# A change to a kernel

A Trainium2 kernel in raw Bass. Each change is traced through the code before it is run; then its result is given, and at the end why.

## The kernel

This version passes the check below. Parts that the changes do not touch are left out, as marked.

~~~python
import numpy as np
import concourse.bass as bass
from concourse import mybir
from contextlib import ExitStack
F32 = mybir.dt.float32
F32R = mybir.dt.float32r
I32 = mybir.dt.int32
ALU = mybir.AluOpType
ACT = mybir.ActivationFunctionType
AX = mybir.AxisListType
EPS = 1e-5
TOPK = 3
def count(chunk, per, plus=0):
    k, r = chunk
    return k * (2 * per) + (r * per + plus)
def count_slot(chunk, per):
    k, r = chunk
    return k * per + ((r // 2 + 1) * per)
def held(eng, name, value):
    if isinstance(value, int):
        return value
    reg = eng.alloc_register(name)
    eng.reg_mov(reg, value)
    return reg
def before(chunk, n=1):
    return (chunk[0], chunk[1] - n)
def after(chunk):
    return (chunk[0], chunk[1] + 1)
def gated_moe_block(nc, x, itok, ctx_w, g_xattn, g_ffn, router_W, router_b, sW1, sb1, sW2, sb2,
                    eW1, eb1, eW2, eb2, out):
    NB, S, D = x.shape
    NMAT = ctx_w.shape[0]
    E = router_W.shape[1]
    NE = E + 1
    Q = 4
    TI = 4
    CS = Q * TI
    C = CS * NB
    NCHUNK = S // CS
    P = 128
    H = sW1.shape[1]
    assert D == P and H == P and NB == 32 and NCHUNK % 2 == 0
# ... lines 43 to 54 stand in the diff
    with ctx:
        def sb(name, shape, dt=F32):
            return ctx.enter_context(nc.sbuf_tensor(name, shape, dt))
        def ps(name, shape):
            return ctx.enter_context(nc.psum_tensor(name, shape, F32))
        def sem(name):
            return ctx.enter_context(nc.semaphore(name))
        scratch = nc.dram_tensor("gates_scratch", (NCHUNK, E, C), F32, kind="Internal").ap()
        ident = sb("ident", [P, P])
        ctxT = sb("ctxT", [P, NMAT, P])
        W1h, W1l = sb("W1h", [P, NE, H], F32R), sb("W1l", [P, NE, H], F32R)
        W2h, W2l = sb("W2h", [P, NE, D], F32R), sb("W2l", [P, NE, D], F32R)
        W2n = sb("W2n", [P, NE, D])
        rWh, rWl = sb("rWh", [P, NE], F32R), sb("rWl", [P, NE], F32R)
        rW = sb("rW", [P, NE])
        rb = sb("rb", [P, E])
        idx_raw, idx_neg, idx = sb("idx_raw", [1, S], I32), sb("idx_neg", [1, S], I32), sb("idx", [1, S], I32)
# ... lines 72 to 88 stand in the diff
        pr = sb("pr", [P, TI, EW])
        rest = sb("rest", [P, TI, EW])
        top = sb("top", [P, TI, 8])
        cw = sb("cw", [P, TI, NE])
        cwT = [sb(f"cwT{p}", [NE, C]) for p in range(2)]
        cwB = [sb(f"cwB{p}", [P, E, C]) for p in range(2)]
        t = [sb(f"t{n}", [P, C]) for n in range(NT)]
        th = [sb(f"th{n}", [P, C], F32R) for n in range(NT)]
        tl = [sb(f"tl{n}", [P, C], F32R) for n in range(NT)]
        ysb = sb("ysb", [P, C])
# ... lines 99 to 104 stand in the diff
        tp = ps("tp", [P, C])
        att = ps("att", [P, C])
        misc = ps("misc", [P, C])
# ... lines 108 to 129 stand in the diff
            ("logits", "logits_biased", "logit_max", "logits_shifted", "exps", "exp_sum", "exp_sum_inv",
             "probs", "top8", "top3", "top_removed", "gates"))
        s_t3, s_cwT = sem("gates_transposed"), sem("gatesT_copied")
        s_z, s_a, s_hi, s_loP, s_loD, s_h2 = (sem(n) for n in
            ("z_done", "t_ready", "t_hi", "t_lo_pool", "t_lo_vector", "y_added"))
        s_y, s_ys, s_t4, s_fin = (sem(n) for n in ("y_done", "y_copied", "y_transposed", "out_ready"))
        block = ctx.enter_context(nc.Block())
# ... lines 137 to 158 stand in the diff
                      .then_inc(s_wg[r % 2], 16)
            def spread_gates(c):
                k, r = c
                used = held(sp, f"used{r}", count(before(c, 1), NE)) if r >= 2 else 0
                written = held(sp, f"written{r}", count(c, 16, 16))
                sp.wait_ge(s_cwT, count(c, 1, 1))
                sp.dma_start(scratch[bass.ds(k * 2 + r, 1), :, :].rearrange("a e c -> (a e) c"),
                             cwT[r % 2][0:E, :]).then_inc(s_scr, 16)
# ... lines 167 to 174 stand in the diff
                    sp.dma_start(cwB[r % 2][:, es[0]:es[-1] + 1, :].rearrange("p e c -> p (e c)"),
                                 src.partition_broadcast(P)).then_inc(s_cwb[r % 2][g], 16)
            def store(c):
                k, r = c
                sp.wait_ge(s_fin, count(c, 1, 1))
                for q in range(Q):
                    rows = out[:, bass.ds(k * (2 * CS) + (r * CS + TI * q), TI), :]
                    sp.dma_start(rows.rearrange("b i d -> b (i d)"),
# ... lines 183 to 215 stand in the diff
            store((INNER, 1))
            for p in range(2):
                sp.wait_ge(s_out[p], 16 * Q * (NCHUNK // 2))
        @block.gpsimd
        def _(pool):
            pool.memset(ident[:, :], 0.0).then_inc(s_ident, 1)
            pool.wait_ge(s_ident, 1)
            pool.affine_select(out=ident[:, :], in_=ident[:, :], compare_op=ALU.not_equal, fill=1.0,
                               base=0, pattern=[[-1, P]], channel_multiplier=1).then_inc(s_ident, 1)
            pool.memset(cw[:, :, E:NE], 1.0).then_inc(s_fill, 1)
# ... lines 226 to 249 stand in the diff
                    pool.wait_ge(s_hi, count(c, NE, u + 1))
                    if c[1] > 0 or u >= NT:
                        pool.wait_ge(s_h2, count(c, NE, u + 1 - NT))
                    pool.tensor_tensor(tl[n][:, :], t[n][:, :], th[n][:, :].bitcast(F32),
                                       ALU.subtract).then_inc(s_loP, 1)
            experts((0, 0))
            with pool.Fori(0, INNER) as k:
                for r in (1, 2):
                    experts((k, r))
            experts((INNER, 1), False)
        @block.tensor
        def _(pe):
            def product(ps_out, wh, wl, xh, xl, start, stop, inc=None):
                nc.tensor.matmul(ps_out, wh, xh, start=start, stop=False)
                nc.tensor.matmul(ps_out, wh, xl, start=False, stop=False)
                return nc.tensor.matmul(ps_out, wl, xh, start=False, stop=stop)
# ... lines 266 to 278 stand in the diff
                    for q in range(Q):
                        mm = nc.tensor.matmul(att[32 * q:32 * q + 32, i * D:(i + 1) * D],
                                              xnT[:, i, 32 * q:32 * q + 32], Wg[c[1] % 2][:, TI * q + i, :],
# ... lines 282 to 288 stand in the diff
            def router(c):
                p = c[1] % 2
                pe.wait_ge(s_x2h, count(c, 1, 1))
                pe.wait_ge(s_x2l, count(c, 1, 1))
                if c[1] == 0:
                    pe.wait_ge(s_wrest, 2)
                if c[1] > 1:
                    pe.wait_ge(s_fin, count(before(c), 1))
                for i in range(TI):
                    sl = slice(i * P, (i + 1) * P)
                    mm = product(misc[:, i * NE:(i + 1) * NE], x2h[p][:, sl], x2l[p][:, sl],
                                 rWh[:, :], rWl[:, :], True, True)
                mm.then_inc(s_lg, 1)
            def transpose_gates(c):
                pe.wait_ge(s_cw, count(c, 1, 1))
                for i in range(TI):
                    mm = nc.tensor.transpose(tp[0:NE, i * P:(i + 1) * P], cw[:, i, :], ident[:, :])
                mm.then_inc(s_t3, 1)
            def first(c, u):
# ... lines 308 to 310 left out
                if c[1] > 0 or u >= NZ:
                    pe.wait_ge(s_a, count(c, NE, u + 1 - NZ))
                product(z[u % NZ][:, :], W1h[:, u, :], W1l[:, u, :], x2h[p][:, :], x2l[p][:, :],
                        True, True).then_inc(s_z, 1)
            def second(c, u):
# ... lines 316 to 319 left out
                if u in POOL_LO:
                    pe.wait_ge(s_loP, lo_count(c, u, POOL_LO))
                else:
                    pe.wait_ge(s_loD, lo_count(c, u, DVE_LO))
                product(y[:, :], W2h[:, u, :], W2l[:, u, :], th[n][:, :], tl[n][:, :],
                        u == 0, False).then_inc(s_h2, 1)
            def finish_y(c):
                nc.tensor.matmul(y[:, :], offrows[:, :], cwT[c[1] % 2][:, :], start=False, stop=True)\
                  .then_inc(s_y, 1)
            def transpose_y(c, logits_of):
                pe.wait_ge(s_ys, count(c, 1, 1))
                pe.wait_ge(s_lb, count(logits_of, 1, 1))
                for i in range(TI):
                    mm = nc.tensor.transpose(misc[:, i * P:(i + 1) * P], ysb[:, i * P:(i + 1) * P], ident[:, :])
# ... lines 334 to 367 stand in the diff
                        second(before(c), NE + u - LAG)
# ... lines 369 to 385 stand in the diff
                for r in (1, 2):
                    experts((k, r), True)
            experts((INNER, 1), False)
            for u in range(NE - LAG, NE):
                second((INNER, 1), u)
            finish_y((INNER, 1))
            transpose_y((INNER, 1), (INNER, 1))
        @block.scalar
        def _(act):
# ... lines 395 to 397 left out
            act.dma_start(b1rows[E:NE, :], sb1.rearrange("(a n) -> a n", a=1)).then_inc(s_bias, 16)
            act.dma_start(b2rows[0:E, :], eb2).then_inc(s_bias, 16)
# ... lines 400 to 405 stand in the diff
                    act.wait_ge(s_att, count(c, 1))
                nc.scalar.activation(xnT[:, :, :].rearrange("p i t -> p (i t)"), tp[:, :], ACT.Copy).then_inc(s_e1, 1)
            def hi_x2(c):
                act.wait_ge(s_t2, count(c, 1, 1))
                if c[1] > 1:
                    act.wait_ge(s_z, count(before(c), NE))
                nc.scalar.activation(x2h[c[1] % 2][:, :], tp[:, :], ACT.Copy).then_inc(s_x2h, 1)
# ... lines 413 to 416 left out
            def copy_gates(c):
                act.wait_ge(s_t3, count(c, 1, 1))
                if c[1] > 1:
                    act.wait_ge(s_y, count(before(c), 1))
                    act.wait_ge(s_scr, count(before(c), 16))
                nc.scalar.activation(cwT[c[1] % 2][:, :], tp[0:NE, :], ACT.Copy).then_inc(s_cwT, 1)
            def copy_y(c):
                act.wait_ge(s_y, count(c, 1, 1))
                if c[1] > 0:
                    act.wait_ge(s_t4, count(c, 1))
                nc.scalar.activation(ysb[:, :], y[:, :], ACT.Copy).then_inc(s_ys, 1)
# ... lines 428 to 466 stand in the diff
                    experts((k, r), True)
            experts((INNER, 1), False)
# ... lines 469 to 510 stand in the diff
                nc.vector.tensor_tensor(x2l[p][:, :], tp[:, :], x2h[p][:, :].bitcast(F32),
                                        ALU.subtract).then_inc(s_x2l, 1)
            def over_experts(a):
                return a[:, :].unsqueeze(2).to_broadcast([P, TI, E])
            def shift_logits(c):
                dve.wait_ge(s_lg, count(c, 1, 1))
                if c[1] > 0:
                    dve.wait_ge(s_exp, count(c, 1))
                nc.vector.tensor_tensor(lg[:, :, :], misc[:, 0:TI * NE].rearrange("p (i e) -> p i e", i=TI)[:, :, 0:E],
                                        rb[:, :].unsqueeze(1).to_broadcast([P, TI, E]), ALU.add).then_inc(s_lb, 1)
                dve.wait_ge(s_lb, count(c, 1, 1))
                nc.vector.reduce_max(mx[:, :], lg[:, :, :], AX.X).then_inc(s_mx, 1)
                dve.wait_ge(s_mx, count(c, 1, 1))
                nc.vector.tensor_tensor(lg[:, :, :], lg[:, :, :], over_experts(mx), ALU.subtract).then_inc(s_sub, 1)
            def choose(c):
                dve.wait_ge(s_exp, count(c, 1, 1))
                nc.vector.reduce_sum(sm[:, :], ex[:, :, :], AX.X).then_inc(s_sm, 1)
                dve.wait_ge(s_sm, count(c, 1, 1))
                nc.vector.reciprocal(rs[:, :], sm[:, :]).then_inc(s_rc, 1)
                dve.wait_ge(s_rc, count(c, 1, 1))
                nc.vector.tensor_tensor(pr[:, :, 0:E], ex[:, :, :], over_experts(rs), ALU.mult).then_inc(s_pr, 1)
                dve.wait_ge(s_fill, 2)
                dve.wait_ge(s_pr, count(c, 1, 1))
                for i in range(TI):
                    last = nc.vector.max(top[:, i, :], pr[:, i, 0:E])
                last.then_inc(s_top, 1)
                dve.wait_ge(s_top, count(c, 1, 1))
                nc.vector.memset(top[:, :, TOPK:8], -1.0).then_inc(s_low, 1)
                dve.wait_ge(s_fill, 2)
                dve.wait_ge(s_low, count(c, 1, 1))
                for i in range(TI):
                    last = nc.vector.match_replace(rest[:, i, :], top[:, i, :], pr[:, i, :], 0.0)
                last.then_inc(s_mr, 1)
                dve.wait_ge(s_mr, count(c, 1, 1))
                if c[1] > 0:
                    dve.wait_ge(s_t3, count(c, 1))
                nc.vector.tensor_tensor(cw[:, :, 0:E], pr[:, :, 0:E], rest[:, :, 0:E], ALU.subtract).then_inc(s_cw, 1)
            def add_y(c):
                k, r = c
                p = r % 2
                dve.wait_ge(s_t4, count(c, 1, 1))
# ... lines 552 to 559 stand in the diff
                dve.wait_ge(s_z, count(c, NE, u + 1))
                if r > 0 or u >= NT:
                    v = (u - NT) % NE
                    of = c if u >= NT else before(c)
                    dve.wait_ge(s_hi, count(c, NE, u + 1 - NT))
                    if v in POOL_LO:
                        dve.wait_ge(s_loP, lo_count(of, v, POOL_LO))
                    else:
                        dve.wait_ge(s_loD, lo_count(of, v, DVE_LO))
                if u == 0:
                    nc.vector.tensor_scalar(t[n][:, :], z[u % NZ][:, :], nb1T[:, 0:1], None, ALU.max).then_inc(s_a, 1)
                    return
                for g, es in enumerate(GROUP):
                    if es[0] == u - 1:
                        dve.wait_ge(s_cwb[r % 2][g], count_slot(c, 16))
                nc.vector.scalar_tensor_tensor(t[n][:, :], z[u % NZ][:, :], nb1T[:, u:u + 1],
                                               cwB[r % 2][:, u - 1, :], ALU.max, ALU.mult).then_inc(s_a, 1)
            def low(c, u):
# ... lines 578 to 580 left out
                    dve.wait_ge(s_h2, count(c, NE, u + 1 - NT))
                nc.vector.tensor_tensor(tl[n][:, :], t[n][:, :], th[n][:, :].bitcast(F32),
# ... lines 583 to 605 stand in the diff
            nc.vector.tensor_scalar(idx_neg[:, :], idx_raw[:, :], 0.0, float(NMAT), ALU.is_lt, ALU.mult).then_inc(s_idv, 1)
            dve.wait_ge(s_idv, 1)
# ... lines 608 to 614 stand in the diff
            nc.vector.tensor_copy(rWh[:, :], rW[:, :]).then_inc(s_wrest, 1)
            dve.wait_ge(s_wrest, 1)
            nc.vector.tensor_tensor(rWl[:, :], rW[:, :], rWh[:, :].bitcast(F32), ALU.subtract).then_inc(s_wrest, 1)
            dve.wait_ge(s_b1T, 1)
            nc.vector.tensor_copy(b1T[:, :], misc[:, 0:NE]).then_inc(s_b1c, 1)
# ... lines 620 to 635 stand in the diff
                    experts((k, r), True)
            experts((INNER, 1), False)
            add_y((INNER, 1))
_INS = ['x', 'itok_S_0_31', 'ctx_1024', 'g_xattn', 'g_ffn', 'L0_ffn_router_W', 'L0_ffn_router_b', 'L0_ffn_sW1',
        'L0_ffn_sb1', 'L0_ffn_sW2', 'L0_ffn_sb2', 'L0_ffn_eW1', 'L0_ffn_eb1', 'L0_ffn_eW2', 'L0_ffn_eb2']
def kernel(**inputs):
# ... lines 642 to 647 left out
    for name in _INS:
        a = _np.ascontiguousarray(inputs[name])
        arrays[f"in_{name}"] = a
        args.append(nc.dram_tensor(f"in_{name}", a.shape, _mybir.dt.from_np(a.dtype), kind="ExternalInput").ap())
    x = arrays["in_x"]
    out = nc.dram_tensor("out_dram", x.shape, _mybir.dt.from_np(x.dtype), kind="ExternalOutput").ap()
# ... lines 654 to 656 left out
~~~

## The check

Each version is built for the chip and then run in the instruction-level simulator with its race detector on. The run must end, and the outputs must be finite and agree with the reference within bounds. A version can fail by a data race, a semaphore race, a deadlock, NaN or inf, wrong values, a read of memory that it has not written, or a refusal by the build. The simulator fills memory that was never written with NaN and refuses most reads of bytes that still belong to an earlier tile.

## Change 1, to the kernel above

~~~diff
--- before.py
+++ after.py
@@ -43,12 +43,16 @@
     NZ = 4
     NT = 4
     LAG = 3
+    P_T1, P_CR, P_TY, P_T2, P_RT, P_T3 = 1, 3, 4, 9, 10, 13
+    A_N1, A_XT, A_YC, A_N2, A_H2, A_EX, A_CG = 0, 2, 2, 7, 9, 10, 12
+    V_AX, V_AY, V_S2, V_NM, V_LO, V_SH, V_CH = 4, 5, 5, 7, 9, 10, 11
+    P_RS = 6
     CG = 4
     GROUP = [range(0, 3), range(3, 7), range(7, 11), range(11, 15)]
     PADK = TOPK + 5
     EW = E + 5
-    POOL_LO = [u for u in range(NE) if u % 3 != 1]
-    DVE_LO = [u for u in range(NE) if u % 3 == 1]
+    DVE_LO = [1, 6, 10, 15]
+    POOL_LO = [u for u in range(NE) if u not in DVE_LO]
     def lo_count(chunk, u, mine):
         return count(chunk, len(mine), len([v for v in mine if v <= u]))
     ctx = ExitStack()
@@ -72,17 +76,19 @@
         gates_in, tg = sb("gates_in", [P, 2]), sb("tg", [P, 2])
         b1rows, b2rows, offrows = sb("b1rows", [NE, H]), sb("b2rows", [NE, D]), sb("offrows", [NE, D])
         b1T, nb1T, offT = sb("b1T", [P, NE]), sb("nb1T", [P, NE]), sb("offT", [P, NE])
-        xin = [sb(f"xin{p}", [P, TI, D]) for p in range(2)]
-        x1 = [sb(f"x1_{p}", [P, TI, D]) for p in range(2)]
+        NTILE = NCHUNK * TI
+        xs = sb("xs", [P, NTILE, D])
         xn = sb("xn", [P, TI, D])
         xn2 = sb("xn2", [P, TI, D])
         xnT = sb("xnT", [P, TI, P])
         Wg = [sb(f"Wg{p}", [P, CS, P]) for p in range(2)]
         x2h = [sb(f"x2h{p}", [P, C], F32R) for p in range(2)]
         x2l = [sb(f"x2l{p}", [P, C], F32R) for p in range(2)]
-        stats = sb("stats", [P, TI, 6])
-        mv = sb("mv", [P, TI, 2])
-        veps, rstd, mhalf = sb("veps", [P, TI]), sb("rstd", [P, TI]), sb("mhalf", [P, TI])
+        stats1, mv1 = sb("stats1", [P, NTILE, 6]), sb("mv1", [P, NTILE, 2])
+        veps1, rstd1, nmr1 = sb("veps1", [P, NTILE]), sb("rstd1", [P, NTILE]), sb("nmr1", [P, NTILE])
+        stats2, mv2 = sb("stats2", [P, TI, 6]), sb("mv2", [P, TI, 2])
+        veps2, rstd2, nmr2 = sb("veps2", [P, TI]), sb("rstd2", [P, TI]), sb("nmr2", [P, TI])
+        mhalf = sb("mhalf", [P, NTILE])
         lg = sb("lg", [P, TI, E])
         ex = sb("ex", [P, TI, E])
         mx, sm, rs = sb("mx", [P, TI]), sb("sm", [P, TI]), sb("rs", [P, TI])
@@ -99,6 +105,7 @@
         ob = [sb(f"ob{p}", [P, TI, D]) for p in range(2)]
         early = cwB[1][:, :, :].rearrange("p e c -> p (e c)")
         ctxn = early[:, 0:NMAT * P].rearrange("p (m d) -> p m d", m=NMAT)
+        ctx0 = cwB[0][:, :, :].rearrange("p e c -> p (e c)")[:, 0:CS * P].rearrange("p (n d) -> p n d", n=CS)
         W1n = early[:, NMAT * P:NMAT * P + NE * H].rearrange("p (e h) -> p e h", e=NE)
         z = [ps(f"z{n}", [P, C]) for n in range(NZ)]
         y = ps("y", [P, C])
@@ -108,22 +115,24 @@
         s_idx, s_gate, s_bias, s_w1, s_w2, s_rw = (sem(n) for n in
             ("idx_loaded", "g_loaded", "bias_loaded", "W1_loaded", "W2_loaded", "router_loaded"))
         s_ctx = [sem(f"ctx_loaded{n}") for n in range(2)]
-        s_x = [sem(f"x_loaded{p}") for p in range(2)]
+        s_x = [sem("x_first_loaded"), sem("x_rest_loaded")]
+        s_c0 = [sem(f"ctx_first_loaded{i}") for i in range(TI)]
         s_wg = [sem(f"gathered{p}") for p in range(2)]
         s_scr = sem("gates_written")
         s_cwb = [[sem(f"gates_spread{p}_{g}") for g in range(CG)] for p in range(2)]
         s_out = [sem(f"out_stored{p}") for p in range(2)]
         s_ident, s_idv, s_idxok, s_rwpad, s_tg = (sem(n) for n in
             ("ident_made", "idx_step", "idx_ready", "router_padded", "tanh_ready"))
-        s_ctp, s_ctev = sem("ctx_transposed"), sem("ctx_copied")
+        s_ctp, s_ctA, s_ctD = sem("ctx_transposed"), sem("ctx_copied_scalar"), sem("ctx_copied_vector")
         s_b1T, s_b1c, s_off, s_offc, s_offT, s_offr = (sem(n) for n in
             ("b1_transposed", "b1_copied", "off_summed", "off_copied", "off_transposed", "off_ready"))
-        s_whi, s_wlo, s_wrest = sem("W_hi_made"), sem("W_lo_made"), sem("rW_split")
+        s_whi, s_wlo, s_w2lo, s_wrest = (sem(n) for n in ("W_hi_made", "W1_lo_made", "W2_lo_made", "rW_split"))
         s_fill, s_mh = sem("fillers_set"), sem("minus_half_set")
-        s_bn, s_ag, s_ve, s_rs1, s_xn = (sem(n) for n in
-            ("ln1_stats", "ln1_meanvar", "ln1_var_eps", "ln1_rstd", "ln1_done"))
-        s_bn2, s_ag2, s_ve2, s_rs2, s_xn2 = (sem(n) for n in
-            ("ln2_stats", "ln2_meanvar", "ln2_var_eps", "ln2_rstd", "ln2_done"))
+        s_bn, s_ag, s_ve, s_rs1, s_nm1, s_xn = (sem(n) for n in
+            ("ln1_stats", "ln1_meanvar", "ln1_var_eps", "ln1_rstd", "ln1_shift", "ln1_done"))
+        s_bn2, s_ag2, s_ve2, s_rs2, s_nm2, s_xn2 = (sem(n) for n in
+            ("ln2_stats", "ln2_meanvar", "ln2_var_eps", "ln2_rstd", "ln2_shift", "ln2_done"))
+        s_c0t, s_c0c = sem("ctx_first_transposed"), sem("ctx_first_copied")
         s_t1, s_e1, s_att, s_x1, s_t2, s_x2h, s_x2l = (sem(n) for n in
             ("xn_transposed", "xnT_copied", "att_done", "x1_ready", "xn2_transposed", "x2_hi", "x2_lo"))
         s_lg, s_lb, s_mx, s_sub, s_exp, s_sm, s_rc, s_pr, s_top, s_low, s_mr, s_cw = (sem(n) for n in
@@ -137,22 +146,23 @@
         INNER = NCHUNK // 2 - 1
         @block.sync
         def _(sp):
-            def load_x(c):
+            def load_x(c0, c1, loaded):
+                for q in range(Q):
+                    rows = x.rearrange("b (c q i) d -> q b c (i d)", q=Q, i=TI)[q, :, c0:c1, :]
+                    sp.dma_start(xs[32 * q:32 * q + 32, c0 * TI:c1 * TI, :].rearrange("p (c i) d -> p c (i d)", i=TI),
+                                 rows).then_inc(loaded, 16)
+            def matrices_of(c):
+                k, r = c
+                return nc.values_load_multi_w_load_instructions(
+                    idx[0:1, bass.ds(k * (2 * CS) + r * CS, CS)], engines=(sp.engine,), min_val=0, max_val=NMAT - 1,
+                    skip_runtime_bounds_check_because="brought into range on the chip")[1]
+            def gather(c, at):
                 k, r = c
                 if r >= 2:
-                    sp.wait_ge(s_x1, count(before(c, 2), 1, 1))
-                for q in range(Q):
-                    rows = x[:, bass.ds(k * (2 * CS) + (r * CS + TI * q), TI), :]
-                    sp.dma_start(xin[r % 2][32 * q:32 * q + 32, :, :].rearrange("p i d -> p (i d)"),
-                                 rows.rearrange("b i d -> b (i d)")).then_inc(s_x[r % 2], 16)
-            def gather(c):
-                k, r = c
-                at = [sp.value_load(idx[0:1, bass.ds(k * (2 * CS) + (r * CS + n), 1)],
-                                    min_val=0, max_val=NMAT - 1) for n in range(CS)]
-                if r >= 2:
                     sp.wait_ge(s_att, count(before(c, 2), 1, 1))
-                if r == 0:
-                    sp.wait_ge(s_ctev, NMAT // TI)
+                if r == 1:
+                    sp.wait_ge(s_ctA, NMAT // TI // 2)
+                    sp.wait_ge(s_ctD, NMAT // TI // 2)
                 for n in range(CS):
                     sp.dma_start(Wg[r % 2][:, n, :],
                                  ctxT[:, bass.ds(at[n], 1), :].rearrange("p a o -> p (a o)"))\
@@ -167,8 +177,10 @@
                 if r >= 2:
                     sp.wait_ge(s_a, used)
                 elif r == 1:
-                    sp.wait_ge(s_wlo, 4)
+                    sp.wait_ge(s_wlo, 2)
                     sp.wait_ge(s_ctp, NMAT // TI)
+                else:
+                    sp.wait_ge(s_c0t, TI)
                 sp.wait_ge(s_scr, written)
                 for g, es in enumerate(GROUP):
                     src = scratch[bass.ds(k * 2 + r, 1), es[0]:es[-1] + 1, :].rearrange("a e c -> (a e c)")
@@ -183,33 +195,39 @@
                                  ob[r % 2][32 * q:32 * q + 32, :, :].rearrange("p i d -> p (i d)"))\
                       .then_inc(s_out[r % 2], 16)
             sp.dma_start(idx_raw[:, :], itok.rearrange("(a n) -> a n", a=1)).then_inc(s_idx, 16)
-            load_x((0, 0))
-            load_x((0, 1))
+            load_x(0, 1, s_x[0])
+            sp.wait_ge(s_idxok, 1)
+            at = matrices_of((0, 0))
+            for i in range(TI):
+                for q in range(Q):
+                    sp.dma_start(ctx0[:, i * Q + q, :],
+                                 ctx_w[bass.ds(at[TI * q + i], 1), :, :].rearrange("a o d -> (a o) d"))\
+                      .then_inc(s_c0[i], 16)
             half = NMAT // 2
             for n in range(2):
                 sp.dma_start(ctxn[:, n * half:(n + 1) * half, :],
                              ctx_w[n * half:(n + 1) * half].rearrange("m o d -> o m d")).then_inc(s_ctx[n], 16)
             sp.dma_start(W1n[:, 0, :], sW1).then_inc(s_w1, 16)
             sp.dma_start(W1n[:, 1:NE, :], eW1.rearrange("e d h -> d e h")).then_inc(s_w1, 16)
+            load_x(1, NCHUNK, s_x[1])
             sp.dma_start(W2n[:, 0, :], sW2).then_inc(s_w2, 16)
             sp.dma_start(W2n[:, 1:NE, :], eW2.rearrange("e h d -> h e d")).then_inc(s_w2, 16)
-            sp.wait_ge(s_idxok, 1)
-            gather((0, 0))
-            gather((0, 1))
+            at = matrices_of((0, 1))
             spread_gates((0, 0))
-            load_x((0, 2))
-            gather((0, 2))
+            gather((0, 1), at)
+            at = matrices_of((0, 2))
             spread_gates((0, 1))
+            gather((0, 2), at)
             with sp.Fori(0, INNER - 1) as k:
                 for r in (1, 2):
+                    at = matrices_of((k, r + 2))
                     store((k, r - 1))
-                    load_x((k, r + 2))
-                    gather((k, r + 2))
                     spread_gates((k, r + 1))
+                    gather((k, r + 2), at)
             store((INNER - 1, 0))
-            load_x((INNER - 1, 3))
-            gather((INNER - 1, 3))
+            at = matrices_of((INNER - 1, 3))
             spread_gates((INNER - 1, 2))
+            gather((INNER - 1, 3), at)
             store((INNER - 1, 1))
             spread_gates((INNER - 1, 3))
             store((INNER, 0))
@@ -226,24 +244,22 @@
             pool.memset(pr[:, :, E:EW], -1.0).then_inc(s_fill, 1)
             pool.memset(mhalf[:, :], -0.5).then_inc(s_mh, 1)
             pool.wait_ge(s_mh, 1)
-            def rsqrt(c, ve, rsd):
-                pool.wait_ge(ve, count(c, 1, 1))
-                pool.tensor_tensor(rstd[:, :], veps[:, :], mhalf[:, :], ALU.pow).then_inc(rsd, 1)
-            rsqrt((0, 0), s_ve, s_rs1)
+            def rsqrt(veps, rstd, ve, rsd, turn):
+                pool.wait_ge(ve, turn)
+                pool.tensor_tensor(rstd, veps, mhalf[:, 0:veps.shape[-1]], ALU.pow).then_inc(rsd, 1)
+            rsqrt(veps1[:, 0:TI], rstd1[:, 0:TI], s_ve, s_rs1, 1)
+            rsqrt(veps2[:, :], rstd2[:, :], s_ve2, s_rs2, 1)
+            rsqrt(veps1[:, TI:NTILE], rstd1[:, TI:NTILE], s_ve, s_rs1, 2)
             half = NE // 2
-            for n, (raw, hi, lo) in enumerate(((W1n, W1h, W1l), (W2n, W2h, W2l))):
-                for m in range(2):
-                    pool.wait_ge(s_whi, 2 * n + m + 1)
-                    sl = slice(m * half, (m + 1) * half)
-                    pool.tensor_tensor(lo[:, sl, :], raw[:, sl, :], hi[:, sl, :].bitcast(F32),
-                                       ALU.subtract).then_inc(s_wlo, 1)
-            rsqrt((0, 0), s_ve2, s_rs2)
+            for m in range(2):
+                pool.wait_ge(s_whi, m + 3)
+                sl = slice(m * half, (m + 1) * half)
+                pool.tensor_tensor(W2l[:, sl, :], W2n[:, sl, :], W2h[:, sl, :].bitcast(F32),
+                                   ALU.subtract).then_inc(s_w2lo, 1)
             def experts(c, front=True):
                 for u in range(NE):
-                    if front and u == 0:
-                        rsqrt(after(c), s_ve, s_rs1)
-                    if front and u == 4:
-                        rsqrt(after(c), s_ve2, s_rs2)
+                    if front and u == P_RS:
+                        rsqrt(veps2[:, :], rstd2[:, :], s_ve2, s_rs2, count(after(c), 1, 1))
                     if u not in POOL_LO:
                         continue
                     n = u % NT
@@ -266,13 +282,18 @@
             def transpose_xn(c):
                 if c[1] > 0:
                     pe.wait_ge(s_cwT, count(c, 1))
-                pe.wait_ge(s_xn, count(c, 1, 1))
+                pe.wait_ge(s_xn, count(c, 2, 2))
                 for i in range(TI):
                     mm = nc.tensor.transpose(tp[:, i * P:(i + 1) * P], xn[:, i, :], ident[:, :])
                 mm.then_inc(s_t1, 1)
             def cross(c):
                 pe.wait_ge(s_e1, count(c, 1, 1))
-                pe.wait_ge(s_wg[c[1] % 2], count_slot(c, 16 * CS))
+                if c[1] == 0:
+                    pe.wait_ge(s_c0c, TI)
+                elif c[1] % 2:
+                    pe.wait_ge(s_wg[1], count_slot(c, 16 * CS))
+                else:
+                    pe.wait_ge(s_wg[0], count_slot(before(c, 2), 16 * CS))
                 if c[1] > 0:
                     pe.wait_ge(s_x1, count(c, 1))
                 for i in range(TI):
@@ -282,7 +303,7 @@
                                               start=True, stop=True)
                 mm.then_inc(s_att, 1)
             def transpose_xn2(c):
-                pe.wait_ge(s_xn2, count(c, 1, 1))
+                pe.wait_ge(s_xn2, count(c, 2, 2))
                 for i in range(TI):
                     mm = nc.tensor.transpose(tp[:, i * P:(i + 1) * P], xn2[:, i, :], ident[:, :])
                 mm.then_inc(s_t2, 1)
@@ -334,34 +355,47 @@
                 mm.then_inc(s_t4, 1)
             pe.wait_ge(s_ident, 2)
             transpose_xn((0, 0))
-            for m in range(NMAT // TI):
-                if m * TI % (NMAT // 2) == 0:
-                    pe.wait_ge(s_ctx[m * TI // (NMAT // 2)], 16)
-                if m >= NZ:
-                    pe.wait_ge(s_ctev, m + 1 - NZ)
-                for i in range(TI):
-                    mm = nc.tensor.transpose(z[m % NZ][:, i * P:(i + 1) * P], ctxn[:, m * TI + i, :], ident[:, :])
-                mm.then_inc(s_ctp, 1)
+            for i in range(TI):
+                pe.wait_ge(s_c0[i], 16 * Q)
+                for q in range(Q):
+                    mm = nc.tensor.transpose(z[i][:, q * P:(q + 1) * P], ctx0[:, i * Q + q, :], ident[:, :])
+                mm.then_inc(s_c0t, 1)
             pe.wait_ge(s_bias, 64)
             nc.tensor.transpose(misc[:, 0:NE], b1rows[:, :], ident[0:NE, 0:NE]).then_inc(s_b1T, 1)
             cross((0, 0))
+            def transpose_ctx(m):
+                if m * TI % (NMAT // 2) == 0:
+                    pe.wait_ge(s_ctx[m * TI // (NMAT // 2)], 16)
+                if m < NZ:
+                    pe.wait_ge(s_c0c, m + 1)
+                else:
+                    pe.wait_ge(s_ctD if m % 2 else s_ctA, (m - NZ) // 2 + 1)
+                for i in range(TI):
+                    mm = nc.tensor.transpose(z[m % NZ][:, i * P:(i + 1) * P], ctxn[:, m * TI + i, :], ident[:, :])
+                mm.then_inc(s_ctp, 1)
+            transpose_xn2((0, 0))
             pe.wait_ge(s_b1c, 2)
+            router((0, 0))
+            for m in range(NZ):
+                transpose_ctx(m)
+            transpose_gates((0, 0))
+            for m in range(NZ, NMAT // TI):
+                transpose_ctx(m)
             pe.wait_ge(s_w2, 32)
             for e in range(NE):
                 mm = nc.tensor.matmul(misc[:, e:e + 1], W2n[:, (e + 1) % NE, :], b1T[:, e:e + 1], start=True, stop=True)
             mm.then_inc(s_off, 1)
-            transpose_xn2((0, 0))
-            pe.wait_ge(s_offc, 1)
-            nc.tensor.transpose(misc[0:NE, P:2 * P], offT[:, :], ident[:, :]).then_inc(s_offT, 1)
-            pe.wait_ge(s_offr, 1)
-            router((0, 0))
-            pe.wait_ge(s_ctev, NMAT // TI)
-            pe.wait_ge(s_wlo, 4)
+            pe.wait_ge(s_ctA, NMAT // TI // 2)
+            pe.wait_ge(s_ctD, NMAT // TI // 2)
+            pe.wait_ge(s_wlo, 2)
             def experts(c, front, prev=True):
                 for u in range(NE):
                     first(c, u)
-                    if u == 0 and not prev:
-                        transpose_gates(c)
+                    if u == LAG - 1 and not prev:
+                        pe.wait_ge(s_offc, 1)
+                        nc.tensor.transpose(misc[0:NE, P:2 * P], offT[:, :], ident[:, :]).then_inc(s_offT, 1)
+                        pe.wait_ge(s_offr, 1)
+                        pe.wait_ge(s_w2lo, 2)
                     if u >= LAG:
                         second(c, u - LAG)
                     elif prev:
@@ -369,17 +403,17 @@
                     if u == LAG - 1 and prev:
                         finish_y(before(c))
                     if front:
-                        if u == 1:
+                        if u == P_T1:
                             transpose_xn(after(c))
-                        if u == 4:
+                        if u == P_CR:
                             cross(after(c))
-                        if u == 7:
+                        if u == P_T2:
                             transpose_xn2(after(c))
-                        if u == 8:
+                        if u == P_RT:
                             router(after(c))
-                        if u == 11:
+                        if u == P_T3:
                             transpose_gates(after(c))
-                    if u == LAG + 1 and prev:
+                    if u == P_TY and prev:
                         transpose_y(before(c), c)
             experts((0, 0), True, prev=False)
             with pe.Fori(0, INNER) as k:
@@ -400,6 +434,18 @@
             act.dma_start(b2rows[E:NE, :], sb2.rearrange("(a n) -> a n", a=1)).then_inc(s_bias, 16)
             act.dma_start(rW[:, 0:E], router_W).then_inc(s_rw, 16)
             act.dma_start(rb[:, :], router_b.partition_broadcast(P)).then_inc(s_rw, 16)
+            def norm(c, i0, dst, rstd, nmr, done, dyn):
+                k, r = c
+                for i in (i0, i0 + 1):
+                    at = bass.ds(k * (2 * TI) + (r * TI + i), 1)
+                    own = at if dyn else slice(i, i + 1)
+                    last = nc.scalar.activation(dst[:, i, :], xs[:, at, :].rearrange("p a d -> p (a d)"),
+                                                ACT.Identity, bias=nmr[:, own], scale=rstd[:, own])
+                last.then_inc(done, 1)
+            def norm1(c, i0):
+                norm(c, i0, xn, rstd1, nmr1, s_xn, True)
+            def norm2(c, i0):
+                norm(c, i0, xn2, rstd2, nmr2, s_xn2, False)
             def copy_xnT(c):
                 act.wait_ge(s_t1, count(c, 1, 1))
                 if c[1] > 0:
@@ -428,39 +474,60 @@
             def experts(c, front, prev=True):
                 for u in range(NE):
                     n = u % NT
+                    if front and u == A_N1:
+                        act.wait_ge(s_t1, count(c, 1, 1))
+                    if front and u == A_N2:
+                        act.wait_ge(s_nm2, count(after(c), 1, 1))
+                        act.wait_ge(s_t2, count(c, 1, 1))
                     act.wait_ge(s_a, count(c, NE, u + 1))
                     if c[1] > 0 or u >= NT:
                         act.wait_ge(s_h2, count(c, NE, u + 1 - NT))
                     nc.scalar.activation(th[n][:, :], t[n][:, :], ACT.Copy).then_inc(s_hi, 1)
-                    if u == 0 and not prev:
-                        copy_gates(c)
                     if front:
-                        if u == 1:
+                        if u in (A_N1, A_N1 + 1):
+                            norm1(after(c), 2 * (u - A_N1))
+                        if u == A_XT:
                             copy_xnT(after(c))
-                        if u == 6:
+                        if u in (A_N2, A_N2 + 1):
+                            norm2(after(c), 2 * (u - A_N2))
+                        if u == A_H2:
                             hi_x2(after(c))
-                        if u == 8:
+                        if u == A_EX:
                             exps(after(c))
-                        if u == 10:
+                        if u == A_CG:
                             copy_gates(after(c))
-                    if u == LAG - 1 and prev:
+                    if u == A_YC and prev:
                         copy_y(before(c))
             act.wait_ge(s_gate, 32)
             nc.scalar.activation(tg[:, :], gates_in[:, :], ACT.Tanh).then_inc(s_tg, 1)
+            act.wait_ge(s_nm1, 1)
+            norm1((0, 0), 0)
+            norm1((0, 0), 2)
             copy_xnT((0, 0))
-            for m in range(0, NMAT // TI):
-                act.wait_ge(s_ctp, m + 1)
-                nc.scalar.activation(ctxT[:, m * TI:(m + 1) * TI, :].rearrange("p m o -> p (m o)"), z[m % NZ][:, :],
-                                     ACT.Copy).then_inc(s_ctev, 1)
+            for i in range(TI):
+                act.wait_ge(s_c0t, i + 1)
+                nc.scalar.activation(Wg[0][:, i:CS:TI, :], z[i][:, :].rearrange("p (q o) -> p q o", q=Q),
+                                     ACT.Copy).then_inc(s_c0c, 1)
+            act.wait_ge(s_nm2, 1)
+            norm2((0, 0), 0)
+            norm2((0, 0), 2)
+            hi_x2((0, 0))
             half = NE // 2
-            for n, (raw, hi, s) in enumerate(((W1n, W1h, s_w1), (W2n, W2h, s_w2))):
-                act.wait_ge(s, 32)
+            def hi_weights(raw, hi, loaded):
+                act.wait_ge(loaded, 32)
                 for m in range(2):
                     sl = slice(m * half, (m + 1) * half)
                     nc.scalar.activation(hi[:, sl, :].rearrange("p e h -> p (e h)"),
                                          raw[:, sl, :].rearrange("p e h -> p (e h)"), ACT.Copy).then_inc(s_whi, 1)
-            hi_x2((0, 0))
             exps((0, 0))
+            hi_weights(W1n, W1h, s_w1)
+            copy_gates((0, 0))
+            for m in range(0, NMAT // TI, 2):
+                act.wait_ge(s_ctp, m + 1)
+                nc.scalar.activation(ctxT[:, m * TI:(m + 1) * TI, :].rearrange("p m o -> p (m o)"), z[m % NZ][:, :],
+                                     ACT.Copy).then_inc(s_ctA, 1)
+            hi_weights(W2n, W2h, s_w2)
+            act.wait_ge(s_nm1, 2)
             experts((0, 0), True, prev=False)
             with act.Fori(0, INNER) as k:
                 for r in (1, 2):
@@ -469,42 +536,38 @@
             copy_y((INNER, 1))
         @block.vector
         def _(dve):
-            def norm(c, turn, src, dst, bn, ag, ve, rsd, done):
-                for i in range(TI):
-                    last = nc.vector.bn_stats(stats[:, i, :], src[:, i, :])
-                last.then_inc(bn, 1)
-                dve.wait_ge(s_fill, 2)
+            def means(stats, mv, veps, first, n, bn, ag, ve, turn, filled=False):
+                if filled:
+                    dve.wait_ge(s_fill, 2)
                 dve.wait_ge(bn, turn)
-                for i in range(TI):
+                for i in range(first, first + n):
                     last = nc.vector.bn_aggr(mv[:, i, :], stats[:, i, :])
                 last.then_inc(ag, 1)
-                dve.wait_ge(ag, count(c, 1, 1))
-                nc.vector.tensor_scalar_add(veps[:, :], mv[:, :, 1], EPS).then_inc(ve, 1)
-                dve.wait_ge(rsd, count(c, 1, 1))
-                for i in range(TI):
-                    last = nc.vector.tensor_scalar(dst[:, i, :], src[:, i, :], mv[:, i, 0:1], rstd[:, i:i + 1],
-                                                   ALU.subtract, ALU.mult)
-                last.then_inc(done, 1)
-            def norm1(c):
-                turn = held(dve, f"norm1_{c[1]}", count(c, 1, 1))
-                dve.wait_ge(s_x[c[1] % 2], count_slot(c, 16 * Q))
+                dve.wait_ge(ag, turn)
+                nc.vector.tensor_scalar_add(veps[:, first:first + n], mv[:, first:first + n, 1], EPS).then_inc(ve, 1)
+            def shifts(mv, rstd, nmr, first, n, rsd, nm, turn):
+                dve.wait_ge(rsd, turn)
+                nc.vector.scalar_tensor_tensor(nmr[:, first:first + n], mv[:, first:first + n, 0], -1.0,
+                                               rstd[:, first:first + n], ALU.mult, ALU.mult).then_inc(nm, 1)
+            def stats1_of(first, n, turn):
+                dve.wait_ge(s_x[turn - 1], 16 * Q)
+                for i in range(first, first + n):
+                    last = nc.vector.bn_stats(stats1[:, i, :], xs[:, i, :])
+                last.then_inc(s_bn, 1)
+                means(stats1, mv1, veps1, first, n, s_bn, s_ag, s_ve, turn)
+            def x_of(c, i=0, n=TI):
+                k, r = c
+                return xs[:, bass.ds(k * (2 * TI) + (r * TI + i), n), :].rearrange("p i d -> p (i d)")
+            def add_cross(c):
+                dve.wait_ge(s_att, count(c, 1, 1))
                 if c[1] > 0:
-                    dve.wait_ge(s_t1, count(c, 1))
-                norm(c, turn, xin[c[1] % 2], xn, s_bn, s_ag, s_ve, s_rs1, s_xn)
-            def add_cross(c):
-                p = c[1] % 2
-                if c[1] > 1:
-                    dve.wait_ge(s_fin, count(before(c), 1))
-                dve.wait_ge(s_att, count(c, 1, 1))
-                nc.vector.scalar_tensor_tensor(x1[p][:, :, :].rearrange("p i d -> p (i d)"), att[:, :], tg[:, 0:1],
-                                               xin[p][:, :, :].rearrange("p i d -> p (i d)"),
-                                               ALU.mult, ALU.add).then_inc(s_x1, 1)
-            def norm2(c):
-                turn = held(dve, f"norm2_{c[1]}", count(c, 1, 1))
-                dve.wait_ge(s_x1, count(c, 1, 1))
-                if c[1] > 0:
-                    dve.wait_ge(s_t2, count(c, 1))
-                norm(c, turn, x1[c[1] % 2], xn2, s_bn2, s_ag2, s_ve2, s_rs2, s_xn2)
+                    dve.wait_ge(s_xn, count(c, 2, 2))
+                nc.vector.scalar_tensor_tensor(x_of(c), att[:, :], tg[:, 0:1], x_of(c), ALU.mult, ALU.add)\
+                  .then_inc(s_x1, 1)
+            def stats2_of(c, i0):
+                for i in (i0, i0 + 1):
+                    last = nc.vector.bn_stats(stats2[:, i, :], x_of(c, i, 1))
+                last.then_inc(s_bn2, 1)
             def lo_x2(c):
                 p = c[1] % 2
                 dve.wait_ge(s_x2h, count(c, 1, 1))
@@ -552,8 +615,7 @@
                 if r >= 2:
                     dve.wait_ge(s_out[p], count_slot(before(c, 2), 16 * Q))
                 nc.vector.scalar_tensor_tensor(ob[p][:, :, :].rearrange("p i d -> p (i d)"), misc[:, :], tg[:, 1:2],
-                                               x1[p][:, :, :].rearrange("p i d -> p (i d)"),
-                                               ALU.mult, ALU.add).then_inc(s_fin, 1)
+                                               x_of(c), ALU.mult, ALU.add).then_inc(s_fin, 1)
             def scale(c, u):
                 n = u % NT
                 k, r = c
@@ -583,23 +645,39 @@
                                         ALU.subtract).then_inc(s_loD, 1)
             def experts(c, front, prev=True):
                 for u in range(NE):
+                    if front and u == V_S2:
+                        turn = held(dve, f"ln2_turn{c[1]}", count(after(c), 2, 2))
+                        dve.wait_ge(s_x1, count(after(c), 1, 1))
                     scale(c, u)
+                    if u == LAG - 1 and not prev:
+                        dve.wait_ge(s_offT, 1)
+                        nc.vector.tensor_tensor(offrows[:, :], misc[0:NE, P:2 * P], b2rows[:, :], ALU.add)\
+                          .then_inc(s_offr, 1)
                     if u - 1 in DVE_LO:
                         low(c, u - 1)
-                    if u == LAG + 2 and prev:
+                    if front:
+                        if u == V_AX:
+                            add_cross(after(c))
+                        if u in (V_S2, V_S2 + 1):
+                            stats2_of(after(c), 2 * (u - V_S2))
+                        if u == V_S2 + 1:
+                            dve.wait_ge(s_fill, 2)
+                            dve.wait_ge(s_bn2, turn)
+                            for i in range(TI):
+                                last = nc.vector.bn_aggr(mv2[:, i, :], stats2[:, i, :])
+                            last.then_inc(s_ag2, 1)
+                            dve.wait_ge(s_ag2, count(after(c), 1, 1))
+                            nc.vector.tensor_scalar_add(veps2[:, :], mv2[:, :, 1], EPS).then_inc(s_ve2, 1)
+                        if u == V_NM:
+                            shifts(mv2, rstd2, nmr2, 0, TI, s_rs2, s_nm2, count(after(c), 1, 1))
+                        if u == V_LO:
+                            lo_x2(after(c))
+                        if u == V_SH:
+                            shift_logits(after(c))
+                        if u == V_CH:
+                            choose(after(c))
+                    if u == V_AY and prev:
                         add_y(before(c))
-                    if front:
-                        if u == 0:
-                            norm1(after(c))
-                        if u == LAG + 2:
-                            add_cross(after(c))
-                            norm2(after(c))
-                        if u == 6:
-                            lo_x2(after(c))
-                        if u == 8:
-                            shift_logits(after(c))
-                        if u == 9:
-                            choose(after(c))
                 if NE - 1 in DVE_LO:
                     low(c, NE - 1)
             dve.wait_ge(s_idx, 16)
@@ -608,7 +686,8 @@
             nc.vector.tensor_tensor(idx_raw[:, :], idx_raw[:, :], idx_neg[:, :], ALU.add).then_inc(s_idv, 1)
             dve.wait_ge(s_idv, 2)
             nc.vector.tensor_scalar(idx[:, :], idx_raw[:, :], 0.0, float(NMAT - 1), ALU.max, ALU.min).then_inc(s_idxok, 1)
-            norm1((0, 0))
+            stats1_of(0, TI, 1)
+            shifts(mv1, rstd1, nmr1, 0, TI, s_rs1, s_nm1, 1)
             nc.vector.memset(rW[:, E:NE], 0.0).then_inc(s_rwpad, 1)
             dve.wait_ge(s_rwpad, 1)
             dve.wait_ge(s_rw, 32)
@@ -620,16 +699,36 @@
             nc.vector.tensor_scalar(nb1T[:, 0:1], misc[:, E:NE], -1.0, None, ALU.mult)
             nc.vector.tensor_scalar(nb1T[:, 1:NE], misc[:, 0:E], -1.0, None, ALU.mult).then_inc(s_b1c, 1)
             dve.wait_ge(s_tg, 1)
+            dve.wait_ge(s_xn, 2)
             add_cross((0, 0))
-            norm2((0, 0))
-            dve.wait_ge(s_off, 1)
-            nc.vector.tensor_copy(offT[:, :], misc[:, 0:NE]).then_inc(s_offc, 1)
-            dve.wait_ge(s_offT, 1)
-            nc.vector.tensor_tensor(offrows[:, :], misc[0:NE, P:2 * P], b2rows[:, :], ALU.add).then_inc(s_offr, 1)
+            dve.wait_ge(s_x1, 1)
+            stats2_of((0, 0), 0)
+            stats2_of((0, 0), 2)
+            dve.wait_ge(s_bn2, 2)
+            for i in range(TI):
+                last = nc.vector.bn_aggr(mv2[:, i, :], stats2[:, i, :])
+            last.then_inc(s_ag2, 1)
+            dve.wait_ge(s_ag2, 1)
+            nc.vector.tensor_scalar_add(veps2[:, :], mv2[:, :, 1], EPS).then_inc(s_ve2, 1)
+            shifts(mv2, rstd2, nmr2, 0, TI, s_rs2, s_nm2, 1)
             lo_x2((0, 0))
             dve.wait_ge(s_fill, 2)
             shift_logits((0, 0))
             choose((0, 0))
+            for m in range(1, NMAT // TI, 2):
+                dve.wait_ge(s_ctp, m + 1)
+                nc.vector.tensor_copy(ctxT[:, m * TI:(m + 1) * TI, :].rearrange("p m o -> p (m o)"), z[m % NZ][:, :])\
+                  .then_inc(s_ctD, 1)
+            half = NE // 2
+            for m in range(2):
+                dve.wait_ge(s_whi, m + 1)
+                sl = slice(m * half, (m + 1) * half)
+                nc.vector.tensor_tensor(W1l[:, sl, :], W1n[:, sl, :], W1h[:, sl, :].bitcast(F32),
+                                        ALU.subtract).then_inc(s_wlo, 1)
+            stats1_of(TI, NTILE - TI, 2)
+            dve.wait_ge(s_off, 1)
+            nc.vector.tensor_copy(offT[:, :], misc[:, 0:NE]).then_inc(s_offc, 1)
+            shifts(mv1, rstd1, nmr1, TI, NTILE - TI, s_rs1, s_nm1, 2)
             experts((0, 0), True, prev=False)
             with dve.Fori(0, INNER) as k:
                 for r in (1, 2):
~~~

### Trace

**1. Hunks in diff order.**
- Constants: `P_*`, `A_*`, `V_*` slots; `DVE_LO = [1, 6, 10, 15]`.
- Buffers: `xs` replaces `xin`/`x1`; `stats1`..`nmr1` and `stats2`..`nmr2`; `ctx0` aliases `cwB[0]`.
- Semaphores: `s_c0`, `s_c0t`, `s_c0c`, `s_ctA`/`s_ctD`, `s_w2lo`, `s_nm1`, `s_nm2`; `s_x` means first/rest.
- SP: bulk x loads, 16 direct matrix loads into `ctx0`, index loads split from gathers, spreads moved before gathers.
- Pool: rsqrt at u=6; only W2 low halves.
- PE: prologue reordered, slots moved, off-row transpose at u=2.
- ACT: both normalisations, `Wg[0]` copy, even context copies.
- DVE: statistics and shifts, in-place `add_cross`, odd context copies, W1 low halves.

**2. Sizes.** GROUP ends at 14, so E=15, NE=16, C=512. The index name and the early alias point to NMAT=32, with 8 context groups. `ctx0` needs 16·128=2048 words of 7680. S is not printed, so the SBUF total cannot be formed; `xs` grows with S while 8 KiB of `xin`/`x1` goes away. This stays a residual risk.

**3. Chunk 0 matrices.** Is the order permuted? Slot `i*Q+q` holds `at[TI*q+i]`. PE puts it at `z[i]` column block q; ACT writes `Wg[0][:, i:CS:TI, :]`, whose q-th entry is i+4q. `cross` reads `TI*q+i`. These agree. Each `s_c0[i]` gets 4·16=64, as awaited. The spread into `cwB[0]` waits `s_c0t` for 4, so the alias is dead first. `cross` waits `s_c0c` for 4.

**4. Context groups through z.** Groups 0 to 3 wait `s_c0c, m + 1`. Group 4 waits `s_ctA` 1 (group 0), 5 waits `s_ctD` 1 (group 1), 6 and 7 wait for 2 (groups 2 and 3). Before the experts PE waits 4 and 4, so every z bank is evacuated. The spread into `cwB[1]` waits `s_ctp` 8 and `s_wlo` 2; the latter follows `s_whi`, so W1n is dead.

**5. Prologue misc bank.** Logits now precede the off-row sums in misc columns 0..15. Can the sums overwrite unread logits? PE runs `transpose_gates((0, 0))` first, which waits `s_cw`; DVE produces that after waiting `s_lb`, the read of misc. The off transpose waits `s_offc`, and PE then waits `s_offr`. The router waits `s_b1c` 2 before it writes. No same-bank access remains open.

**6. Prologue cycle test.** ACT blocks in `copy_gates((0, 0))` until `s_t3`. PE needs groups 0..3 (of ACT's signals only `s_c0c`, already done) and `s_cw`. DVE needs exps, which ACT issues earlier. Then DVE and ACT evacuate groups alternately. DVE's W1 low needs `s_whi` 2, done before `copy_gates`. Pool's order is `s_ve` 1, `s_ve2` 1, `s_ve` 2, `s_whi` 3 and 4; DVE raises these in that order and ACT raises `s_whi` without Pool. ACT finally waits `s_nm1` 2; DVE needs `s_off`, which needs the groups and W2n. No cycle. DVE's `s_offT` at u=2 follows `scale(2)`, and PE sends `first(2)` before that transpose; PE's `s_w2lo` wait is on Pool work already enabled.

**7. SP order.** Spread (0,0) precedes gather (0,1). Spread needs `s_cwT` 1, from the prologue. Gather (0,1) needs `s_ctA`/`s_ctD` 4, also prologue. Spread (0,1) needs cross (0,1), whose gather is already issued. In the loop at k=0, r=1: store chunk 0, spread chunk 2, gather chunk 3. Chunk 3's cross is in experts of chunk 2, after that spread. The last trip has the same shape.

**8. Gather counts.** Chunk 2, (0,2): `count_slot((0,0), 256)`=256, the first real gather into slot 0. (k,2) gives (k+1)·256. Odd chunk (0,3): 512, the second. Reuse of slot 0 waits `s_att` 1, which follows the ACT copy.

**9. Steady slots, front chunk d.** ACT u=0,1 writes xn after `s_t1` of c; PE u=1 waits `s_xn` at `count(d,2,2)`. ACT's u=1 copy needs only `second` 13 of the former chunk, sent at PE u=0. PE u=3 cross needs `s_e1` from ACT u=2. DVE u=4 `add_cross` needs `s_att`; `scale(4)` needs PE `first(4)` at the following slot, which needs only `s_a` 1. Statistics at u=5,6; Pool u=6 rsqrt; DVE u=7 shift; ACT waits `s_nm2` before copy 7. DVE reaches its shift needing only ACT copy 6 for `low(6)`. Closed.

**10. Later slots.** PE u=9 waits both `s_xn2` increments; ACT's u=8 copy needs `first(8)`, earlier. `lo_x2` at DVE u=9 needs ACT u=9, whose copy needs `first(9)`, sent before the transpose. Router u=10, `shift_logits` u=10, exps u=10, choose u=11. ACT u=12 waits `s_t3`, issued only at PE u=13. Is that a cycle? PE u=13 needs `s_a` 10 and `second(10)`, whose low half DVE makes at u=11 before `choose`, from ACT copy 10. Choose needs only exps. None needs ACT past 12. Closed.

**11. Low split.** `lo_count` uses 12 and 4 per chunk. At u=3, v=15 uses the former chunk's DVE count; `low(c, 15)` runs after the loop. PE's `second` chooses by POOL_LO, the exact complement.

**12. In-place xs.** `add_cross(d)` overwrites rows ACT reads; it waits `s_xn, count(c, 2, 2)`. For chunk 0, `dve.wait_ge(s_xn, 2)` does so. Statistics wait `s_x1`; ACT's `norm2` waits `s_nm2`, downstream of them. `add_y` only reads. The rest of x arrives under `s_x[1]` 64 before DVE raises `s_nm1` to 2.

**13. Small buffers.** veps2 is rewritten after DVE's own `s_rs2` wait. rstd2 and nmr2 are rewritten only after `lo_x2` of the former chunk waited `s_x2h`, behind the transpose of xn2 and so ACT's read. `s_bn2` counts 2 per chunk, matching `count(after(c), 2, 2)`. The scalars are applied as func(scale·in+bias), which the Trainium skill's ScalarE page allows as per-partition operands: x·rstd − mean·rstd is the same normalisation.

**14. misc and y.** `transpose_y` at u=4 waits `s_lb` of c; router(d) at u=10 waits `s_fin`, raised at DVE u=5. The wait that guards y before `second(c, 0)` is in left-out lines of `second`, so nothing is claimed about it.

**15. Forecast.** No printed line gives a race or cycle. The riskiest access is the in-place `add_cross`, closed by its `s_xn` wait. The unseen S, and so SBUF space, is the main doubt. The version should pass.

Verdict before the run: it passes the check (chance of passing: 82 in 100).

### Result

The version passed the check.

## Why change 1 passed

A near version deadlocked:

~~~text
DeadlockException: Deadlock detected!
simulate(): machine quiescent with 28 timeline(s) still parked — deadlock:
  core 0 I-1132: parked on SemWait { wait: SyncWait { sync_type: semaphore, id: 184, ant_name: Some("t_hi"), wait_mode: sem_ge_imm, wait_value: Some(3), wait_reg: None }, receive_overhead_ns: 35 }
  core 0 I-1500: parked on SemWait { wait: SyncWait { sync_type: semaphore, id: 152, ant_name: Some("ln1_done"), wait_mode: sem_ge_imm, wait_value: Some(4), wait_reg: None }, receive_overhead_ns: 29 }
[cut]
~~~

From that version to this one:

~~~diff
--- before.py
+++ after.py
@@ -649,6 +649,9 @@
                         turn = held(dve, f"ln2_turn{c[1]}", count(after(c), 2, 2))
                         dve.wait_ge(s_x1, count(after(c), 1, 1))
-                    if u > 0 or prev:
-                        scale(c, u)
+                    scale(c, u)
+                    if u == LAG - 1 and not prev:
+                        dve.wait_ge(s_offT, 1)
+                        nc.vector.tensor_tensor(offrows[:, :], misc[0:NE, P:2 * P], b2rows[:, :], ALU.add)\
+                          .then_inc(s_offr, 1)
                     if u - 1 in DVE_LO:
                         low(c, u - 1)
@@ -727,7 +730,4 @@
             nc.vector.tensor_copy(offT[:, :], misc[:, 0:NE]).then_inc(s_offc, 1)
             shifts(mv1, rstd1, nmr1, TI, NTILE - TI, s_rs1, s_nm1, 2)
-            scale((0, 0), 0)
-            dve.wait_ge(s_offT, 1)
-            nc.vector.tensor_tensor(offrows[:, :], misc[0:NE, P:2 * P], b2rows[:, :], ALU.add).then_inc(s_offr, 1)
             experts((0, 0), True, prev=False)
             with dve.Fori(0, INNER) as k:
~~~

The place that could break is the start of chunk 0's experts, where an off-row step joins PE and DVE. PE at u=1 runs `transpose_xn(after(c))`, waiting `ln1_done` for 4, before it issues the off transpose at `u == LAG - 1`, which is 2. ACT brings `s_xn` to 4 only at its u=1, behind `act.wait_ge(s_a, count(c, NE, u + 1))`, that is 2, raised by DVE's `scale` of u=1.

The near version put `dve.wait_ge(s_offT, 1)` after `scale((0, 0), 0)` and before `experts`. DVE then waited for PE's off transpose, PE for `ln1_done` 4, ACT for `s_a` 2, and ACT's wait was on DVE: a cycle. The message shows a wait on `ln1_done` for 4, likely PE, and one on `t_hi` for 3, likely Pool at u=2, a victim after one hi copy. The DVE and ACT waits are not in the printed part.

Here the unconditional `scale(c, u)` stands before `if u == LAG - 1 and not prev:`, so `scale` of 1 and 2 precede the wait. `first` of 1 precedes `transpose_xn` on PE, so `s_a` reaches 2 and the chain moves. The rule is from the code: a wait must not precede, on its own queue, the work that its signal depends on.

On a chip. No chip run of this version is shown, and a pass in the simulator leaves that open.

The trace in hindsight. The forecast was right. Step 6 decided it by noting that the `s_offT` wait "follows `scale(2)`"; step 9 adds PE's u=1 wait on `s_xn`, but the two were not joined into the chain through `s_a` 2.

Step 9 is false in "needs only `second` 13 of the former chunk". ACT's u=1 copy also waits `s_a` for 2, and in chunk 0 it has no `s_h2` wait, because `c[1]` is 0 and u is below `NT`. That omitted wait is the edge that closed the near version's cycle.

Two more clauses are too strong, without harm to the verdict. Step 6 says ACT raises `s_whi` "without Pool", but ACT reaches `hi_weights` only after waiting `s_nm1` 1 and `s_nm2` 1, which follow Pool's first two rsqrts; those stand earlier on Pool's queue, so no cycle arises. Step 10 says "Choose needs only exps", but `choose` also waits `s_t3` of the former chunk, issued in an earlier pass.

Step 2's NMAT was inferred from the index name and the early alias, not printed. The pass settles its doubt over SBUF space. Step 14 left the y guard to unseen lines; the pass found no race there.

To carry over. When a one-time cross-engine exchange is placed among software-pipelined slots, list what each engine must finish before it reaches its half, including waits of other slots ahead of it on the same queue, and check that none depends on work queued behind the other half.
